# A change to a kernel

A Trainium2 kernel in Tile. Each change is traced through the code before it is run; then its result is given, and at the end why.

## The inputs

From the reference program:

~~~python
kernel_name = 'mk_hybrid_d1_jaxref_r4_895a68'
~~~

The reference program's inputs, by name, type and shape:

~~~text
L0_attn_a_x: float32 [2, 2048, 256]
L0_attn_a_wq: float32 [256, 256]
L0_attn_a_wk: float32 [256, 256]
L0_attn_a_wv: float32 [256, 256]
L0_attn_a_wo: float32 [256, 256]
L0_attn_b_Wqk: float32 [256, 512]
L0_attn_b_bqk: float32 [512]
L0_attn_b_Wgate: float32 [256, 16]
L0_attn_b_bgate: float32 [16]
L0_attn_b_Wproj: float32 [256, 256]
L0_attn_b_bproj: float32 [256]
L0_ffn_gate_w: float32 [8, 256]
L0_ffn_w1: float32 [8, 256, 256]
L0_ffn_w2: float32 [8, 256, 256]
~~~

## The kernel

This version passes the check below. Parts that the changes do not touch are left out, as marked.

~~~python
from contextlib import ExitStack
import concourse.bass as bass
import concourse.tile as tile
from concourse import mybir
from concourse._compat import with_exitstack
F32 = mybir.dt.float32
I32 = mybir.dt.int32
BF16 = mybir.dt.bfloat16
AF = mybir.ActivationFunctionType
ALU = mybir.AluOpType
AX = mybir.AxisListType
PSUM = bass.MemoryType.PSUM
DRAM = bass.MemoryType.DRAM
P = 128
B, S, D = 2, 2048, 256
N = B * S
NT = N // P
GT = 4
NG = NT // GT
GW = GT * P
BG = NG // B
NC = D // P
H, HD = 16, 16
HW = HD + 1
EPS_LN = 1e-5
EPS_ATTN = 1e-6
E, F = 8, 256
CAP = N // E
THRESHOLD = 0.9
XR = D + E
NROW = N + CAP
PAD = 256
# ... lines 33 to 41 left out
TOK = D4 + D + H
# ... lines 43 to 45 left out
def _constants():
# ... lines 47 to 49 left out
    parts, first, two, sel = {}, {}, {}, {}
# ... lines 51 to 89 left out
    at, all_parts, cols = {}, [], 0
# ... lines 91 to 96 left out
        at[place] = (begin, cols - begin)
    return np.ascontiguousarray(np.concatenate(all_parts, 1)), at
@with_exitstack
def hybrid_kernel(ctx: ExitStack, tc: tile.TileContext, x, wq, wk, wv, wo, wqk, bqk, wgate, bgate, wproj, bproj,
                  gate_wt, w1t, w2t, consts, out, at):
    nc = tc.nc
    cpool = ctx.enter_context(tc.tile_pool(name="const", bufs=1))
    xpool = ctx.enter_context(tc.tile_pool(name="x", bufs=1))
    dpool = ctx.enter_context(tc.tile_pool(name="dram", bufs=1, space=DRAM))
# ... lines 106 to 110 left out
    def part(t, name):
        o, n = at[name]
        return t[:, o : o + n]
    def weight(src, name, cols, queue, pool=cpool):
# ... lines 115 to 117 left out
    cst = constants(cpool, "parts", F32, nc.scalar)
    two = cpool.tile([P, at["two"][1]], BF16, name="cst_two")
    def con(name):
        return part(cst, name)
    ident = con("ident")
    ident_bf, mask_sb = part(two, "ident_bf"), part(two, "window")
    xt = x.rearrange("b s d -> (b s) d").rearrange("(g n p) d -> g p n d", p=P, n=GT)
    xg = []
# ... lines 126 to 130 left out
    zeros = cpool.tile([P, XR], F32, name="zeros")
# ... lines 132 to 149 left out
        for to, n in ((0, C4), (C4, P - C4)):
# ... lines 151 to 159 left out
    class Norm:
        def __init__(self, pool, xin, n=GT, tag=""):
            self.pool, self.xin, self.n, self.tag = pool, xin, n, tag
            self.stats = pool.tile([P, n, 6], F32, name="ln_stats", tag=f"ln_stats{tag}")
            self.mv = pool.tile([P, n, 2], F32, name="ln_mv", tag=f"ln_mv{tag}")
            self.rstd = pool.tile([P, n], F32, name="ln_rstd", tag=f"ln_rstd{tag}")
        def measure(self, i):
            nc.vector.bn_stats(self.stats[:, i, :], self.xin[:, i, :])
            nc.vector.bn_aggr(self.mv[:, i, :], self.stats[:, i, :])
        def scale(self):
            nc.vector.tensor_scalar_add(self.rstd, self.mv[:, :, 1], EPS_LN)
            nc.gpsimd.tensor_tensor(self.rstd, self.rstd, con("neg_half")[:, 0 : self.n], ALU.pow)
        def apply(self, xn, i):
            nc.vector.tensor_scalar(xn[:, i, 0:D], self.xin[:, i, :], self.mv[:, i, 0:1], self.rstd[:, i : i + 1],
                                    ALU.subtract, ALU.mult)
        def apply_scalar(self, xn, tiles):
            if tiles:
                shift = self.pool.tile([P, self.n], F32, name="ln_shift", tag=f"ln_shift{self.tag}")
                nc.vector.scalar_tensor_tensor(shift, self.mv[:, :, 0], -1.0, self.rstd, ALU.mult, ALU.mult)
            for i in tiles:
                nc.scalar.activation(xn[:, i, 0:D], self.xin[:, i, :], AF.Identity, bias=shift[:, i : i + 1],
                                     scale=self.rstd[:, i : i + 1])
    def transposed(pool, psum, xn, copies=None, n=GT):
        xnT = pool.tile([P, NC, GW], F32, name="xnT", tag="xnT")[:, :, 0 : n * P]
        for c in range(NC):
            pt = psum.tile([P, GW], F32, name="xnT_ps", tag="mm")[:, 0 : n * P]
# ... lines 186 to 192 left out
    def warm(psum, data, n):
        ps = psum.tile([P, D], F32, name="warm_ps", tag="mm")
        for _ in range(n):
            nc.tensor.matmul(ps, data[:, 0:P], data[:, 0:D], start=True, stop=True)
# ... lines 197 to 199 left out
    def measure(of, g, *tiles):
        if g in of:
            for i in tiles:
                of[g].norm.measure(i)
    def linear_attention(route):
        with ExitStack() as st:
            one = st.enter_context(tc.tile_pool(name="la_one", bufs=1))
            wk_sb, wq_sb = (weight(w, f"{n}_sb", D, nc.scalar, one) for w, n in ((wk, "wk"), (wq, "wq")))
            fst = constants(one, "first", F32, nc.scalar)
# ... lines 209 to 211 left out
            mm = st.enter_context(tc.tile_pool(name="la_mm", bufs=3, space=PSUM))
            sc = st.enter_context(tc.tile_pool(name="la_sc", bufs=1, space=PSUM))
            pkv = st.enter_context(tc.tile_pool(name="la_kv", bufs=1, space=PSUM))
            nil = zeros[:, 0:1].to_broadcast([P, GW])
            vms = []
            for n in range(3):
                vm = one.tile([P, 544], F32, name=f"vm{n}")
                nc.gpsimd.memset(vm, 0.0)
                vms.append(vm)
            groups, routes = {}, {}
            class Group:
                def __init__(self, g):
                    self.g, self.begun = g, {}
                    self.norm = Norm(pool, xg[g])
                def normalize(self, on_scalar=()):
                    self.xn = pool.tile([P, GT, XR], F32, name="la_xn", tag="xn", bufs=1)
                    for i in range(GT):
                        if i not in on_scalar:
                            self.norm.apply(self.xn, i)
                    self.norm.apply_scalar(self.xn, on_scalar)
                def transposes(self, copies="ACT"):
                    self.xnT = transposed(pool, mm, self.xn, copies)
                def project(self, w, hf):
                    ps = mm.tile([P, GW], F32, name="qk_ps", tag="mm")
                    for c in range(NC):
                        nc.tensor.matmul(ps, w[:, c, hf * P : (hf + 1) * P], self.xnT[:, c, :],
                                         start=(c == 0), stop=(c == NC - 1))
                    r = pool.tile([P, GW], F32, name="f_relu", tag="f_relu")
                    e = pool.tile([P, GW], F32, name="f_exp", tag="f_exp")
                    nc.scalar.activation(r, ps, AF.Relu)
                    nc.scalar.activation(e, ps, AF.Exp)
                    return r, e
                def feature(self, dst, of):
                    r, e = self.begun.pop(of)
                    nc.vector.scalar_tensor_tensor(dst, e, 1.0, r, ALU.min, ALU.add)
                def keys(self, hf):
                    if hf == 0:
                        self.kT = pool.tile([P, 2, GW], F32, name="kT", tag="kT")
                        self.z = pool.tile([P, 2, GW], F32, name="z", tag="z", bufs=1)
                        self.zl = pool.tile([P, 2], F32, name="z_last", tag="z_last")
                    self.begun["k"] = self.project(wk_sb, hf)
                def key_sums(self, hf):
                    self.feature(self.kT[:, hf, :], "k")
                    init = 0.0 if self.g % BG == 0 else groups[self.g - 1].zl[:, hf : hf + 1]
                    nc.vector.tensor_tensor_scan(self.z[:, hf, :], self.kT[:, hf, :], nil, init, ALU.add, ALU.add)
                    nc.gpsimd.tensor_copy(self.zl[:, hf : hf + 1], self.z[:, hf, GW - 1 : GW])
                def queries(self, hf):
                    if hf == 0:
                        self.qT = pool.tile([P, 2, GW], F32, name="qT", tag="qT", bufs=1)
                    self.begun["q"] = self.project(wq_sb, hf)
                def products(self, hf, engine=nc.gpsimd):
                    self.feature(self.qT[:, hf, :], "q")
                    engine.tensor_tensor(self.z[:, hf, :], self.qT[:, hf, :], self.z[:, hf, :], ALU.mult)
                def normalizers(self):
                    d_ps = mm.tile([P, P], F32, name="den_ps", tag="mm")
                    hr = part(fst, "head_rows").rearrange("p (h r) -> p h r", h=2)
                    for hf in range(2):
                        for i in range(GT):
                            nc.tensor.matmul(d_ps[32 * i : 32 * i + 32, :], hr[:, hf, :],
                                             self.z[:, hf, i * P : (i + 1) * P], start=(hf == 0), stop=(hf == 1))
                    self.den = pool.tile([P, P], F32, name="den", tag="den")
                    nc.vector.tensor_scalar_add(self.den, d_ps, EPS_ATTN)
                    nc.vector.reciprocal(self.den, self.den)
                def divide(self):
                    rh = part(fst, "row_heads").rearrange("p (i h c) -> p i h c", i=GT, h=2)
                    self.qd = qd = pool.tile([P, 2, GW], F32, name="qd", tag="qd")
                    r_ps = [mm.tile([P, GW], F32, name="rden_ps", tag="mm") for _ in range(2)]
                    for hf in range(2):
                        for i in range(GT):
                            nc.tensor.matmul(r_ps[hf][:, i * P : (i + 1) * P], rh[:, i, hf, :], self.den, start=True,
                                             stop=True)
                    for hf in range(2):
                        nc.vector.tensor_tensor(qd[:, hf, :], r_ps[hf], self.qT[:, hf, :], ALU.mult)
                def masked_queries(self, both=False):
                    self.qm = qm = pool.tile([P, 2, 2, GW], F32, name="qm", tag="qm")
                    for par in range(2):
                        o = at["parity"][0] + par
                        if par and both:
# ... lines 290 to 295 stand in the diff
            def finished(g, i):
                if g < NG - 1:
                    if i == 0:
                        routes[g] = route(g, mm)
                    routes[g].norm.measure(i)
                    done = routes[g] if i == GT - 1 else None
                else:
                    if i == 0:
                        end["xr"] = pool.tile([P, GT, XR], F32, name="xr_end", tag="xn", bufs=1)
                    if i % 2 == 0:
                        tails.append(route(g, mm, i, 2, end["xr"]))
                    tails[-1].norm.measure(i % 2)
                    done = tails[-1] if i % 2 else None
                if done:
                    done.store()
                    done.norm.scale()
            class Tile:
                def __init__(self, g, i):
                    self.g, self.i = g, i
                    self.tok = slice(i * P, (i + 1) * P)
                def scores(self):
                    own, tok = groups[self.g], self.tok
                    self.s_ps = s_ps = [sc.tile([P, 4, P], F32, name=f"s_ps{j}", tag=f"sc{j}") for j in range(4)]
                    for hf in range(2):
                        for j in range(4):
                            rows = slice(32 * j, 32 * j + 32)
                            nc.tensor.matmul(s_ps[j][:, 2 * hf : 2 * hf + 2, :], own.kT[rows, hf, tok],
                                             own.qm[rows, :, hf, tok], start=True, stop=True)
                def masks(self):
                    s_ps = self.s_ps
                    causal = part(fst, "causal").unsqueeze(1).to_broadcast([P, 4, P])
                    self.at_sb = []
                    for j in range(4):
                        a = pool.tile([P, 4, P], F32, name="a_sb", tag=f"a{j}")
                        if j == 3:
                            raw = pool.tile([P, 4, P], F32, name="a_raw", tag="a_raw")
                            nc.scalar.copy(raw, s_ps[j])
                            nc.gpsimd.tensor_tensor(a, raw, causal, ALU.mult)
                        else:
                            nc.vector.tensor_tensor(a, s_ps[j], causal, ALU.mult)
                        self.at_sb.append(a)
                def values(self):
                    own, tok = groups[self.g], self.tok
                    v_ps = mm.tile([P, D], F32, name="v_ps", tag="mm")
                    for c in range(NC):
                        nc.tensor.matmul(v_ps, own.xnT[:, c, tok], wv_sb[:, c, :], start=(c == 0), stop=(c == NC - 1))
                    self.vm = vm = vms[(self.g * GT + self.i) % 3]
                    for par in range(2):
# ... lines 344 to 349 stand in the diff
                    self.kt = pool.tile([P, NC, P], F32, name="k_tok", tag="k_tok")
                    nc.scalar.copy(self.kt, k_ps)
                def outputs(self):
                    g, i, vm = self.g, self.i, self.vm
                    qd = groups[g].qd
                    first = g % BG == 0 and i == 0
                    last = g % BG == BG - 1 and i == GT - 1
                    oT_ps = mm.tile([P, 2, P], F32, name="oT_ps", tag="mm")
                    if not first:
                        for hf in range(2):
                            nc.tensor.matmul(oT_ps[:, hf, :], carried["state"][:, hf, :], qd[:, hf, self.tok],
                                             start=(hf == 0), stop=False, skip_group_check=True)
                    for hf in range(2):
                        for par in range(2):
                            for j in range(4):
                                o = par * D + (4 * hf + j) * 32
                                nc.tensor.matmul(oT_ps[32 * j : 32 * j + 32, hf, :], vm[:, o : o + 32],
                                                 self.at_sb[j][:, 2 * hf + par, :],
                                                 start=(first and hf == 0 and par == 0), stop=(hf == 1 and par == 1),
                                                 skip_group_check=True)
                    self.oT = pool.tile([P, NC, P], F32, name="oT", tag="oT")
                    nc.scalar.copy(self.oT, oT_ps)
                    if not last:
                        if first:
                            carried["sums"] = pkv.tile([P, 2, P], F32, name="st_ps", tag="kv")
                        st_ps = carried["sums"]
                        pairs = vm.rearrange("p (a b) -> p a b", a=2)[:, :, 0:D].rearrange(
                            "p a (q s e) -> p q a s e", s=2, e=HD)[:, :, :, 0, :]
                        for hf in range(2):
                            nc.tensor.matmul(st_ps[:, hf, :].rearrange("p (q a e) -> p q a e", a=2, e=HD),
                                             self.kt[:, hf, :], pairs[:, 4 * hf : 4 * hf + 4, :, :],
                                             start=(first and hf == 0), stop=True, skip_group_check=True)
                        carried["state"] = state = spool.tile([P, 2, P], F32, name="state", tag="state")
                        nc.vector.tensor_tensor(state, st_ps,
                                                part(fst, "heads").unsqueeze(1).to_broadcast([P, 2, P]), ALU.mult)
                def project(self):
                    y_ps = mm.tile([P, D], F32, name="wo_ps", tag="mm")
                    for c in range(NC):
                        nc.tensor.matmul(y_ps, self.oT[:, c, :], wo_sb[:, c, :], start=(c == 0), stop=(c == NC - 1))
                    x = xg[self.g][:, self.i, :]
# ... lines 390 to 396 stand in the diff
                elif i == 2:
# ... lines 398 to 404 stand in the diff
                    call(groups, coming, "masked_queries")
                if i == 0:
                    call(routes, past - 1, "probabilities")
                    if coming + 1 < NG:
                        groups[behind] = Group(behind)
                    measure(groups, behind, 0, 1)
                elif i == 1:
# ... lines 412 to 422 stand in the diff
                    call(groups, coming, "keys", 0)
                elif i == 1:
                    call(routes, past, "normalize", range(GT))
                    call(groups, coming, "queries", 0)
# ... lines 427 to 445 stand in the diff
                    call(groups, coming, "keys", 1)
                elif i == 1:
                    call(groups, coming, "products", 0)
                    call(groups, coming, "queries", 1)
                    measure(groups, behind, 2)
                elif i == 2:
                    measure(groups, behind, 3)
                    if behind in groups:
                        groups[behind].norm.scale()
# ... lines 455 to 499 stand in the diff
                tails[1].pairs(nc.vector)
                tails[1].ranks()
    landed = mybir.DependencyInfo(mybir.DependencyClass.Sync, mybir.DependencyReason.DATA)
    order = mybir.DependencyInfo(mybir.DependencyClass.NoSync, mybir.DependencyReason.SCHED_ONLY)
    def router(st, acc, name):
        rows = dpool.tile([NROW, XR], F32, name=f"rows_{name}")
        for k in range(N, NROW, P):
            nc.sync.dma_start(out=rows[k : k + P, :], in_=zeros)
            nc.sync.dma_start(out=acc[k : k + P, :], in_=zeros[:, 0:D])
        acc_t = acc[0:N, :].rearrange("(g n p) d -> g p n d", p=P, n=GT)
        rows_t = rows[0:N, :].rearrange("(g n p) d -> g p n d", p=P, n=GT)
        pool = st.enter_context(tc.tile_pool(name=f"mr_{name}", bufs=1))
        score = pool.tile([P, 2, NT // 2, E], F32, name="score")
        class Route:
            def __init__(self, g, psum, first=0, n=GT, xr=None):
                self.g, self.psum, self.first, self.n, self.xr = g, psum, first, n, xr
                self.tiles = slice(first, first + n)
                self.norm = Norm(pool, xg[g][:, self.tiles, :], n, first or "")
            def store(self):
                nc.sync.dma_start(out=acc_t[self.g, :, self.tiles, :], in_=self.norm.xin)
            def normalize(self, on_scalar=()):
                if self.xr is None:
                    self.xr = pool.tile([P, GT, XR], F32, name="xr", tag="xr")
                self.xr = self.xr[:, self.tiles, :]
                for i in range(self.n):
                    if i not in on_scalar:
                        self.norm.apply(self.xr, i)
                self.norm.apply_scalar(self.xr, on_scalar)
            def transposes(self, copies=None):
                self.xnT = transposed(pool, self.psum, self.xr, copies, self.n)
            def logits(self):
                lt_ps = self.psum.tile([P, P], F32, name="lt_ps", tag="mm")[0 : 32 * self.n]
                for c in range(NC):
                    for i in range(self.n):
                        nc.tensor.matmul(lt_ps[32 * i : 32 * i + 32, :], gate_sb[:, c, :],
                                         self.xnT[:, c, i * P : (i + 1) * P], start=(c == 0), stop=(c == NC - 1))
                self.lt = pool.tile([P, P], F32, name="lt", tag="lt")[0 : 32 * self.n]
                nc.scalar.copy(self.lt, lt_ps)
            def probabilities(self):
                n = self.n
                l_ps = self.psum.tile([P, n, 32], F32, name="l_ps", tag="mm")
                nc.tensor.transpose(l_ps.rearrange("p i r -> p (i r)"), self.lt, ident[0 : 32 * n, 0 : 32 * n])
                l_ps = l_ps[:, :, 0:E]
                mx = pool.tile([P, n], F32, name="r_max", tag=f"r_max{n}")
                nc.vector.reduce_max(mx, l_ps, axis=AX.X)
                ex = pool.tile([P, n, E], F32, name="r_exp", tag=f"r_exp{n}")
                nc.vector.tensor_tensor(ex, l_ps, mx.unsqueeze(2).to_broadcast([P, n, E]), ALU.subtract)
                nc.scalar.activation(ex, ex, AF.Exp)
                self.ex = ex
            def normalized(self):
                ex, n = self.ex, self.n
                sums = pool.tile([P, n], F32, name="r_sum", tag=f"r_sum{n}")
                nc.vector.reduce_sum(sums, ex, axis=AX.X)
                nc.vector.reciprocal(sums, sums)
                self.pr = pool.tile([P, n, E], F32, name="probs", tag=f"probs{self.first or n}")
                nc.vector.tensor_tensor(self.pr, ex, sums.unsqueeze(2).to_broadcast([P, n, E]), ALU.mult)
                nc.gpsimd.tensor_copy(self.xr[:, :, D:XR], self.pr)
                nc.sync.dma_start(out=rows_t[self.g, :, self.tiles, :], in_=self.xr)
            def pairs(self, engine=nc.gpsimd):
                n = self.n
                mine = self.pr.unsqueeze(3).to_broadcast([P, n, E, E])
                theirs = self.pr.unsqueeze(2).to_broadcast([P, n, E, E])
                bef = pool.tile([P, GT, 2, E, E], F32, name="bef", tag="bef")[:, 0:n]
# ... lines 563 to 565 left out
                engine.tensor_tensor(tie.rearrange("p i a b -> p i (a b)"), tie.rearrange("p i a b -> p i (a b)"),
                                     con("earlier").unsqueeze(1).to_broadcast([P, n, E * E]), ALU.mult)
                engine.tensor_tensor(bef[:, :, 0], bef[:, :, 0], tie, ALU.add)
                engine.tensor_tensor(bef[:, :, 1], bef[:, :, 0], theirs, ALU.mult)
                self.bef = bef
            def ranks(self):
                both = pool.tile([P, GT, 2, E], F32, name="both", tag="both")[:, 0 : self.n]
                nc.vector.reduce_sum(both, self.bef, axis=AX.X)
                rank, front = both[:, :, 0, :], both[:, :, 1, :]
                nc.vector.tensor_scalar(front, front, THRESHOLD, -16.0, ALU.is_ge, ALU.mult)
                nc.vector.scalar_tensor_tensor(rank, rank, 1.0, self.pr, ALU.add, ALU.subtract)
                t = (self.g * GT + self.first) // 2
                half = score[:, :, t : t + self.n // 2, :].rearrange("p h t e -> p t h e")
                nc.vector.tensor_tensor(half, front.rearrange("p (t h) e -> p t h e", h=2),
                                        rank.rearrange("p (t h) e -> p t h e", h=2), ALU.subtract)
        return Route, rows, score
    def experts(acc, name, rows, score):
        with ExitStack() as st:
            pool = st.enter_context(tc.tile_pool(name=f"mx_{name}", bufs=2))
            one = st.enter_context(tc.tile_pool(name=f"mo_{name}", bufs=1))
            mm = st.enter_context(tc.tile_pool(name=f"mm_{name}", bufs=4, space=PSUM))
            yp = st.enter_context(tc.tile_pool(name=f"my_{name}", bufs=2, space=PSUM))
            sm = st.enter_context(tc.tile_pool(name=f"ms_{name}", bufs=2, space=PSUM))
# ... lines 589 to 592 left out
            r_ps = sm.tile([P, 2, P], F32, name="r_ps", tag="sm")
# ... lines 594 to 648 left out
            runs, masks = [], []
# ... lines 650 to 706 left out
                row = pool.tile([P, GT], F32, name="row", tag="row")
# ... lines 708 to 737 left out
            for e in range(E):
# ... lines 739 to 751 left out
                for b in range(GT):
# ... lines 753 to 758 left out
                    add = nc.gpsimd.indirect_dma_start(
# ... lines 760 to 763 left out
                    for other in added:
                        tc.add_manual_dep(add.ins, other.ins.name, landed, reason="sums of the expert before")
# ... lines 766 to 770 left out
    def windowed_attention(src, added, route):
        src_t = src[0:N, :].rearrange("(g n p) d -> g p n d", p=P, n=GT)
        with ExitStack() as st:
            one = st.enter_context(tc.tile_pool(name="wa_one", bufs=1))
            pool = st.enter_context(tc.tile_pool(name="wa", bufs=2))
            kpool = st.enter_context(tc.tile_pool(name="wa_k", bufs=2))
            mm = st.enter_context(tc.tile_pool(name="wa_mm", bufs=4, space=PSUM))
# ... lines 778 to 790 left out
            class Group:
                def __init__(self, g):
                    self.g, self.first = g, g % BG == 0
                    self.past = groups.get(g - 1)
                def begin(self):
                    self.norm = Norm(pool, xg[self.g])
                def normalize(self, on_scalar=()):
                    self.xn = pool.tile([P, GT, XR], F32, name="wa_xn", tag="xn", bufs=1)
                    for i in range(GT):
                        if i not in on_scalar:
                            self.norm.apply(self.xn, i)
                    self.norm.apply_scalar(self.xn, on_scalar)
# ... lines 803 to 805 left out
                def transposes(self, copies="ACT"):
                    self.xnT = transposed(pool, mm, self.xn, copies)
                    self.tk = kpool.tile([P, GT, TOK], F32, name="tk", tag="tk")
                    self.own = self.tk[:, :, D4 + C4 : D4 + D]
                def by_token(self, i):
                    ps = mm.tile([P, TOK], F32, name="tk_ps", tag="mm")
# ... lines 812 to 815 left out
                def by_channel(self, m):
                    ps = mm.tile([P, GW], F32, name="wqk_ps", tag="mm")
                    for c in range(NC):
                        nc.tensor.matmul(ps, wf_sb[:, c, m, :], self.xnT[:, c, :], start=(c == 0), stop=(c == NC - 1))
                    if m == 0:
                        self.qm = pool.tile([P, 2, GW], F32, name="wqm", tag="wqm")
                        for par in range(2):
                            o = at["parity_q"][0] + par
                            nc.scalar.activation(self.qm[:, par, :], ps, AF.Identity, bias=bq[:, par : par + 1],
                                                 scale=cst[:, o : o + 1])
                    else:
                        nc.scalar.activation(self.kT[:, PAD : PAD + GW], ps, AF.Identity, bias=bf_sb[:, 1:2])
                def keys_before(self):
                    self.kT = kpool.tile([P, PAD + GW], F32, name="wkT", tag="wkT")
# ... lines 830 to 833 left out
                def shifts(self, a=0, z=GT):
                    own, past = self.own, self.past
# ... lines 836 to 847 left out
                def values(self):
                    tk = self.tk
                    vm = vms[self.g % 3]
                    pairs = tk[:, :, D4 : D4 + C4].rearrange("p i (q s e) -> p i q s e", s=2, e=HD)
# ... lines 852 to 860 left out
                def gates_begin(self):
                    self.gl = gl = pool.tile([P, GT, H], F32, name="gl", tag="gl")
                    gm = pool.tile([P, GT], F32, name="gm", tag="gm")
                    logits = self.tk[:, :, D4 + D : TOK]
# ... lines 865 to 914 left out
            class Tile:
                def __init__(self, g, i):
                    self.g, self.i, self.t = g, i, (g % BG) * GT + i
                def scores(self):
                    i, t = self.i, self.t
                    kT, qm = groups[self.g].kT, groups[self.g].qm
# ... lines 921 to 950 left out
                def maxima(self):
# ... lines 952 to 957 left out
                    self.den = pool.tile([P, H4], F32, name="wden", tag="wden")
# ... lines 959 to 966 left out
                def transpose(self, k):
                    o, w = ((0, 3), (3, 4), (7, 2))[k]
                    skip = max(0, 2 - self.t) if k == 0 else max(0, 1 - self.t) if k == 1 else 0
                    ps = mm.tile([P, w, P], F32, name="pt_ps", tag="mm")
                    for n in range(skip, w):
                        nc.tensor.transpose(ps[:, n, :], self.pr[:, (o + n) * P : (o + n + 1) * P], ident)
                    pt = pool.tile([P, w, P], F32, name="pt", tag=f"pt{k}")
# ... lines 974 to 1018 left out
                def project(self):
                    y_ps = mm.tile([P, D], F32, name="pj_ps", tag="mm")
                    for c in range(NC):
                        nc.tensor.matmul(y_ps, self.cT[:, c, :], wproj_sb[:, c, :], start=(c == 0), stop=(c == NC - 1))
                    x = xg[self.g][:, self.i, :]
                    nc.vector.tensor_tensor(x, y_ps, x, ALU.add)
# ... lines 1025 to 1128 left out
            for g in range(NG):
                for n in ([slice(i, i + 1) for i in range(GT)] if g == 0 else [slice(0, GT)]):
                    load = nc.sync.dma_start(out=xg[g][:, n, :], in_=src_t[g, :, n, :])
                    for add in added:
                        tc.add_manual_dep(load.ins, add.ins.name, landed, reason="sums of the last expert")
            with tc.manual_schedule(engines=ORDERED):
                ready = one.tile([P, 1], F32, name="ready")
# ... lines 1136 to 1193 left out
        route, rows, score = router(st, mid, "a")
# ... lines 1195 to 1197 left out
        route, rows, score = router(st, out, "b")
# ... lines 1199 to 1207 left out
    consts, at = _constants()
# ... lines 1209 to 1226 left out
~~~

## The check

Each version is built for the chip and then run in the instruction-level simulator with its race detector on. The run must end, and the outputs must be finite and agree with the reference within bounds. A version can fail by a data race, a semaphore race, a deadlock, NaN or inf, wrong values, a read of memory that it has not written, or a refusal by the build. The simulator fills memory that was never written with NaN and refuses most reads of bytes that still belong to an earlier tile. Tile gives a tile its slot at its first write; tiles of one tag take their slots in the order in which the code first writes them, while other ready work may be reordered; a deadlock over slots is found when the kernel is built.

## Change 1, to the kernel above

~~~diff
--- before.py
+++ after.py
@@ -290,6 +290,78 @@
                             nc.vector.tensor_scalar(qm[:, par, :, :], self.qd, cst[:, o : o + 1], None, ALU.mult)
                         else:
                             nc.scalar.activation(qm[:, par, :, :], self.qd, AF.Copy, scale=cst[:, o : o + 1])
+            class Part:
+                def __init__(self, own, a, z):
+                    self.own, self.a, self.n = own, a, z - a
+                    self.cols = slice(a * P, z * P)
+                    self.norm = Norm(pool, xg[0][:, a:z, :], z - a, f"_from{a}")
+                def normalize(self, on_scalar):
+                    xn = self.own.xn[:, self.a : self.a + self.n, :]
+                    for i in range(self.n):
+                        if i not in on_scalar:
+                            self.norm.apply(xn, i)
+                    self.norm.apply_scalar(xn, on_scalar)
+                    self.xn = xn
+                def transposes(self):
+                    xnT = self.own.xnT[:, :, self.cols]
+                    for c in range(NC):
+                        pt = mm.tile([P, GW], F32, name="xnT_ps", tag="mm")[:, 0 : self.n * P]
+                        for i in range(self.n):
+                            nc.tensor.transpose(pt[:, i * P : (i + 1) * P], self.xn[:, i, c * P : (c + 1) * P], ident)
+                        if c:
+                            nc.vector.tensor_copy(xnT[:, c, :], pt)
+                        else:
+                            nc.scalar.copy(xnT[:, c, :], pt)
+                def project(self, name, hf, relu=nc.scalar):
+                    w = wk_sb if name == "k" else wq_sb
+                    ps = mm.tile([P, GW], F32, name="qk_ps", tag="mm")[:, 0 : self.n * P]
+                    for c in range(NC):
+                        nc.tensor.matmul(ps, w[:, c, hf * P : (hf + 1) * P], self.own.xnT[:, c, self.cols],
+                                         start=(c == 0), stop=(c == NC - 1))
+                    r = pool.tile([P, GW], F32, name="f_relu", tag="f_relu")[:, 0 : self.n * P]
+                    e = pool.tile([P, GW], F32, name="f_exp", tag="f_exp")[:, 0 : self.n * P]
+                    nc.scalar.activation(e, ps, AF.Exp)
+                    if relu is nc.vector:
+                        nc.vector.tensor_scalar(r, ps, 0.0, None, ALU.max)
+                    else:
+                        nc.scalar.activation(r, ps, AF.Relu)
+                    self.own.begun[name, hf] = r, e
+                def features(self, name, hf):
+                    to = self.own.kT if name == "k" else self.own.qT
+                    self.own.feature(to[:, hf, self.cols], (name, hf))
+                def key_sums(self, hf):
+                    z = self.own.sums
+                    init = z[:, hf, self.a * P - 1 : self.a * P] if self.a else 0.0
+                    nc.vector.tensor_tensor_scan(z[:, hf, self.cols], self.own.kT[:, hf, self.cols],
+                                                 zeros[:, 0:1].to_broadcast([P, self.n * P]), init, ALU.add, ALU.add)
+                def products(self):
+                    nc.vector.tensor_tensor(self.own.z[:, :, self.cols], self.own.qT[:, :, self.cols],
+                                            self.own.sums[:, :, self.cols], ALU.mult)
+                def normalizers(self):
+                    rows = 32 * self.n
+                    d_ps = mm.tile([P, P], F32, name="den_ps", tag="mm")[0:rows]
+                    hr = part(fst, "head_rows").rearrange("p (h r) -> p h r", h=2)
+                    for hf in range(2):
+                        for i in range(self.n):
+                            n = self.a + i
+                            nc.tensor.matmul(d_ps[32 * i : 32 * i + 32, :], hr[:, hf, :],
+                                             self.own.z[:, hf, n * P : (n + 1) * P], start=(hf == 0), stop=(hf == 1))
+                    self.den = pool.tile([P, P], F32, name="den", tag="den")[0:rows]
+                    nc.vector.tensor_scalar_add(self.den, d_ps, EPS_ATTN)
+                    nc.vector.reciprocal(self.den, self.den)
+                def divide(self, hf):
+                    rh = part(fst, "row_heads").rearrange("p (i h c) -> p i h c", i=GT, h=2)
+                    r_ps = mm.tile([P, GW], F32, name="rden_ps", tag="mm")[:, 0 : self.n * P]
+                    for i in range(self.n):
+                        rows = slice(32 * i, 32 * i + 32)
+                        nc.tensor.matmul(r_ps[:, i * P : (i + 1) * P], rh[rows, i, hf, :], self.den[rows], start=True,
+                                         stop=True)
+                    nc.vector.tensor_tensor(self.own.qd[:, hf, self.cols], r_ps, self.own.qT[:, hf, self.cols], ALU.mult)
+                def masked_queries(self, hf):
+                    qd, qm = (t[..., hf, self.cols] for t in (self.own.qd, self.own.qm))
+                    o = at["parity"][0]
+                    nc.scalar.activation(qm[:, 0], qd, AF.Copy, scale=cst[:, o : o + 1])
+                    nc.vector.tensor_scalar(qm[:, 1], qd, cst[:, o + 1 : o + 2], None, ALU.mult)
             carried = {"state": None, "sums": None}
             tails = []
             end = {}
@@ -344,6 +416,8 @@
                         to = vm[:, par * D : par * D + D].rearrange("p (q s e) -> p q s e", s=2, e=HD)
                         nc.scalar.copy(to[:, :, par, :],
                                        v_ps.rearrange("p (q s e) -> p q s e", s=2, e=HD)[:, :, par, :])
+                    if self.g % BG == BG - 1 and self.i == GT - 1:
+                        return
                     k_ps = mm.tile([P, NC, P], F32, name="kt_ps", tag="mm")
                     for hf in range(2):
                         nc.tensor.transpose(k_ps[:, hf, :], own.kT[:, hf, tok], ident)
@@ -390,7 +464,8 @@
                     nc.vector.tensor_tensor(x, y_ps, x, ALU.add)
             def slot(g, i, now, last):
                 coming, behind, past = g + 1, g + 2, g - 1
-                if now:
+                begun = g == i == 0
+                if not begun:
                     now.scores()
                 if i == 1:
                     call(groups, coming, "key_sums", 1)
@@ -398,7 +473,7 @@
                     call(groups, coming, "products", 1)
                 elif i == 3:
                     call(groups, coming, "divide")
-                if now:
+                if not begun:
                     now.masks()
                     now.values()
                 if i == 3:
@@ -412,11 +487,8 @@
                     call(routes, past - 1, "pairs")
                 elif i == 2:
                     call(routes, past - 1, "ranks")
-                elif g < NG - 1:
+                else:
                     call(groups, behind, "normalize")
-                else:
-                    routes[past].probabilities()
-                    tails[0].normalize()
                 if last:
                     last.outputs()
                 if i == 0:
@@ -427,19 +499,13 @@
                 elif i == 2:
                     call(routes, past, "transposes", "ACT")
                     call(groups, coming, "normalizers")
-                elif g < NG - 1:
+                else:
                     call(routes, past, "logits")
-                else:
-                    tails[0].transposes()
                 if last:
                     last.project()
                     finished(last.g, last.i)
                 if g == NG - 1 and i == 2:
                     routes[past].logits()
-                elif g == NG - 1 and i == 3:
-                    tails[0].logits()
-                    routes[past].normalized()
-                    routes[past].pairs()
                 if i == 0:
                     call(routes, past - 1, "normalized")
                     call(groups, coming, "key_sums", 0)
@@ -455,45 +521,97 @@
                 else:
                     call(groups, behind, "transposes")
             with tc.manual_schedule(engines=ORDERED):
-                warm(mm, zeros, 5)
+                ready = one.tile([P, 1], F32, name="la_ready")
+                nc.scalar.activation(ready, zeros[:, 0:1], AF.Exp)
+                warm(mm, zeros, 6)
                 own, then = (groups.setdefault(g, Group(g)) for g in range(2))
-                measure(groups, 0, *range(GT))
-                own.norm.scale()
-                own.normalize((1, 3))
-                own.transposes(None)
-                measure(groups, 1, 0, 1)
-                own.keys(0)
-                own.queries(0)
-                own.key_sums(0)
-                own.products(0)
-                own.keys(1)
-                own.queries(1)
-                measure(groups, 1, 2, 3)
+                own.xn = pool.tile([P, GT, XR], F32, name="la_xn", tag="xn", bufs=1)
+                own.xnT = pool.tile([P, NC, GW], F32, name="xnT", tag="xnT")
+                own.kT = pool.tile([P, 2, GW], F32, name="kT", tag="kT")
+                own.qT = pool.tile([P, 2, GW], F32, name="qT", tag="qT", bufs=1)
+                own.z = pool.tile([P, 2, GW], F32, name="z", tag="z", bufs=1)
+                own.sums = one.tile([P, 2, GW], F32, name="first_sums")
+                own.zl = own.sums[:, :, GW - 1]
+                own.qd = pool.tile([P, 2, GW], F32, name="qd", tag="qd")
+                own.qm = pool.tile([P, 2, 2, GW], F32, name="qm", tag="qm")
+                one_tile, others = Part(own, 0, 1), Part(own, 1, GT)
+                one_tile.norm.measure(0)
+                one_tile.norm.scale()
+                others.norm.measure(0)
+                one_tile.normalize(())
+                one_tile.transposes()
+                others.norm.measure(1)
+                others.norm.measure(2)
+                others.norm.scale()
+                for hf in range(2):
+                    one_tile.project("k", hf, nc.vector)
+                others.normalize(range(GT - 1))
+                for hf in range(2):
+                    one_tile.features("k", hf)
+                    one_tile.project("q", hf, nc.vector)
+                others.transposes()
+                for hf in range(2):
+                    one_tile.key_sums(hf)
+                    one_tile.features("q", hf)
+                others.project("k", 0)
+                one_tile.products()
+                others.project("k", 1)
+                one_tile.normalizers()
+                others.features("k", 0)
+                measure(groups, 1, 0)
+                for hf in range(2):
+                    one_tile.divide(hf)
+                    one_tile.masked_queries(hf)
+                others.features("k", 1)
+                others.project("q", 0)
+                first = Tile(0, 0)
+                first.scores()
+                others.key_sums(0)
+                others.project("q", 1)
+                others.key_sums(1)
+                for hf in range(2):
+                    others.features("q", hf)
+                others.products()
+                first.masks()
+                first.values()
+                others.normalizers()
+                measure(groups, 1, 1, 2, 3)
                 then.norm.scale()
-                own.key_sums(1)
-                own.products(1, nc.vector)
-                own.normalizers()
+                for hf in range(2):
+                    others.divide(hf)
+                    others.masked_queries(hf)
                 then.normalize(range(GT))
                 then.transposes()
-                own.divide()
-                own.masked_queries(True)
                 nc.gpsimd.dma_start(out=two, in_=consts[:, at["two"][0] : sum(at["two"])])
                 last = None
                 for g in range(NG):
-                    for i in range(GT):
-                        now = Tile(g, i)
+                    for i in range(GT - 1 if g == NG - 1 else GT):
+                        now = Tile(g, i) if g or i else first
                         slot(g, i, now, last)
                         last = now
+                now, before = Tile(NG - 1, GT - 1), routes[NG - 2]
+                now.scores()
+                now.masks()
+                last.outputs()
+                now.values()
+                before.probabilities()
+                now.outputs()
+                tails[0].normalize()
+                last.project()
+                before.normalized()
+                tails[0].transposes()
+                before.pairs()
+                finished(last.g, last.i)
+                now.project()
+                finished(now.g, now.i)
+                tails[0].logits()
                 tails[0].probabilities()
-                last.outputs()
-                last.project()
-                finished(last.g, last.i)
+                tails[1].normalize()
+                tails[1].transposes()
                 tails[0].normalized()
-                tails[1].normalize((0,))
-                routes[NG - 2].ranks()
-                tails[1].transposes()
+                before.ranks()
+                tails[1].logits()
                 tails[0].pairs(nc.vector)
-                tails[1].logits()
                 tails[1].probabilities()
                 tails[0].ranks()
                 tails[1].normalized()
~~~

### Trace

1. Hunks in order.
- Hunk 1 adds `Part`, which works on column ranges of group 0's tiles. It uses PSUM tag `mm` (3 slots) and SBUF tags `f_relu`, `f_exp`, `den`, `ln_*_from0`, `ln_*_from1`.
- Hunk 2 returns early from `values` on the last tile of a batch, so `k_ps` and `kt` are skipped.
- Hunks 3 and 4 skip `scores`, `masks` and `values` in slot (0,0).
- Hunks 5 and 6 take the tail calls out of slot (7,3).
- Hunk 7 adds `la_ready`, `first_sums` and a new prologue, stops the loop at (7,2), and writes the tail by hand.

2. Early return. `kt` is read only under `if not last:` in `outputs`. `last` is `g % BG == BG - 1 and i == GT - 1`, the same condition as the return. Tiles (3,3) and (7,3) never read `kt`.

3. Who writes group 0's columns? `one_tile` covers columns 0..127 and `others` covers 128..511.
- Both write `xn`, `xnT`, `kT`, `qT`, `sums`, `z`, `qd` and `qm`, for hf 0 and 1.
- `first.scores()` reads `kT` and `qm` at tokens 0..127, after `one_tile.masked_queries(1)`.
- `others.key_sums` takes `init` from column 127 of `sums`, which `one_tile.key_sums` wrote. `products` writes `z`, not `sums`, so column 127 still holds the sum.
- `zl = sums[:, :, 511]` has shape [128, 2], and group 1 slices `[:, hf:hf+1]` after `others.key_sums`.
- `qm[..., hf, cols]` gives [128, 2, n·128], so `qm[:, 0]` matches the shape of `qd`.

4. Do `f_relu` and `f_exp` slots deadlock? The pool's `bufs` line is left out. In the passing prologue, `keys(0)` and `queries(0)` both run before `key_sums(0)`; `z` and `qT` pass `bufs=1` of their own in the same pool, so likely at least two slots exist for a tag without it. The new order is:
- k0, k1, free k0, q0, free k1, q1.
- Free q0, free q1, others k0, others k1, free k0, free k1.
- Others q0, q1, free both.

At most two tiles are live at any point.

5. Other tags. The first `den` is last read in `one_tile.divide(1)`, before `others.normalizers()` writes the second. `xn` (bufs=1) is last read by `others.transposes()`, ahead of `then.normalize`. Every `mm` tile of `Part` is written and read inside one method. `s_ps` is held from `first.scores()` to `first.masks()` in its own pool.

6. `project` with a VectorE relu. ScalarE `Exp` and VectorE `max` both read `ps`, one bank. The Trainium skill, page "PSUM — Partial Sum Buffer", counts two readers on different engines as a collision. Tile serializes a same-bank pair of two engines within one tensor, and `ps` is one tensor. The read has one PSUM input and an SBUF output, which is legal.

7. `Part.normalizers`, n=3. The outputs sit at partitions 0, 32 and 64, one quadrant each. `start=(hf == 0)` clears only that quadrant's bits, and hf=1 accumulates. The reads cover rows 0..95, all of them written. For n=1 the rows are 0..31.

8. `Part.divide`, n=3, by hand. `r_ps` is one `mm` tile, [128, 512] fp32, which is 2 KiB per partition and so one bank.
- i=0: `rh[0:32, 0, hf, :]`, `den[0:32]`, output columns 0..127.
- i=1: `rh[32:64, 1, hf, :]`, `den[32:64]`, columns 128..255.
- i=2: `rh[64:96, 2, hf, :]`, `den[64:96]`, columns 256..383.

Each matmul has K=32 and 128 output partitions. The Trainium skill, page "TensorE: Matmul & The Clock Gate", takes the row tile from the operands' start partition and says matmuls in distinct row groups run concurrently. These three are row tiles 0, 32 and 64, and all write the four quadrants of one bank.

Is there anything that orders them? They write disjoint columns, and none reads another's output. Tile gives two TensorE instructions queue order only, and this is not enough across row tiles. The PSUM page says such writes into one bank and quadrant collide.

The old `divide` contracted over the whole `self.den`, K=128, so there was one tile position. `scores` uses row tiles but gives each j its own tile, `tag=f"sc{j}"`. No line in `Part.divide` separates the banks. The conflict therefore stands at `others.divide(0)`, between i=0 and i=1. `one_tile.divide` has one matmul per tile and is clear of it.

9. Values of `divide`. `den` row block i holds tile a+i, and `rh` is indexed by the local i at the same rows. The contents of `row_heads` are left out. The old K=128 use implies that block i selects rows 32i..32i+31, which fits this indexing.

10. Slot (0,0). `begun` skips three calls that `first` already made. `last` is None there. `first.outputs()` runs in slot (0,1), after tile (0,1)'s masks and values, which is the usual overlap. `vms` indices are 0 then 1. For g=7, `coming` and `behind` are 8 and 9. The body of `call` is left out, but it was already used with absent keys.

11. Tail. `tails[0]` is created in `finished(7,0)` during slot (7,1). It is stored and scaled in `finished(7,1)` during slot (7,2), before `tails[0].normalize()`. `routes[6].logits()` runs in slot (7,2).
- `xr_end` has tag `xn` and one slot. Group 7's `xn` was released long before.
- `xnT`: `tails[0]`'s tile is read by `logits` before `tails[1].transposes()`.
- `r_exp2`: `tails[0].normalized()` comes before `tails[1].probabilities()`.
- `bef`: `before.ranks()` comes before `tails[0].pairs`, and `tails[0].ranks()` before `tails[1].pairs`.
- `lt`: `before.probabilities()` comes before `tails[0].logits()`.
- `oT`: `now.outputs()` writes a second tile before `last.project()` reads the first, so two slots keep that write from waiting. The pool likely has at least two by step 4.
- `tails[1].normalize()` follows `finished(7,3)`, which scales it.

12. Space. `first_sums` adds 2·512·4 = 4096 bytes per partition, plus small norm tiles. The total cannot be formed from the printed lines. PSUM stays at 3+4+1 banks. `la_ready` reads `zeros`, whose fill is left out, and `warm` reads it too.

13. Weighing. Slots, first writes and tail order close in steps 2 to 7 and 10 to 11. An SBUF overflow from step 12 would come earlier, at build time, but nothing printed shows it. The row-tile writes in step 8 are unordered on every schedule and are met in the prologue at `others.divide(0)`. The forecast is a PSUM bank conflict, with a smaller chance that the builder refuses it first.

Verdict before the run: it fails with a data race (chance of passing: 22 in 100).

### Result

The version failed with a data race.

~~~text
PsumBankConflict: PSUM bank conflict (core 0): PE WRITE(rden_ps_367) and the earlier PE WRITE(rden_ps_367) both use PSUM bank 1, partitions 0-31, and nothing orders them: the earlier instruction is PE instruction #53 and engine PE is only synchronized with PE instructions through #52. PSUM collision: two Tensor Engine matmuls from different row tiles (stationary operands at SBUF partitions 0 and 32, tiling mode 32x128) write the same PSUM bank quadrant (partitions 0-127 and 0-127) without ordering. The PE array runs different row tiles of one tiling mode concurrently; on trn2 this is NRT error 1004 (PSUM_COLLISION) at 4 or more fp32 columns per matmul and silently wrong sums at 1-2 columns.
Prior Instruction I-368 :  PE Matmult wait:S[Activation_49]>=23 out=[dt.float32@rden_ps_367_set:[[512, 128], [1, 128]]] in=[dt.float32@den_356_set:[[128, 32], [1, 128]], dt.float32@cst_first_137_set+320:[[1344, 32], [1, 128]]] start_tensor_calc=True stop_tensor_calc=True tile_size=(32, 128) tile_position=(0, 0) 
Current Instruction I-369 :  PE Matmult out=[dt.float32@rden_ps_367_set+128:[[512, 128], [1, 128]]] in=[dt.float32@den_356_set+4096:[[128, 32], [1, 128]], dt.float32@cst_first_137_set+43584:[[1344, 32], [1, 128]]] start_tensor_calc=True stop_tensor_calc=True tile_size=(32, 128) tile_position=(32, 0) 
~~~

## Trying a fix

Step 8 found this fault: I-368 and I-369 are i=0 and i=1 of `others.divide(0)`, row tiles 0 and 32 in bank 1 through `rden_ps_367`. A repair must give every i one row tile; contracting all of `self.den`, as the old `divide` did, supplies that without further banks.

~~~diff
--- before.py
+++ after.py
@@ -354,6 +354,5 @@
                     r_ps = mm.tile([P, GW], F32, name="rden_ps", tag="mm")[:, 0 : self.n * P]
                     for i in range(self.n):
-                        rows = slice(32 * i, 32 * i + 32)
-                        nc.tensor.matmul(r_ps[:, i * P : (i + 1) * P], rh[rows, i, hf, :], self.den[rows], start=True,
+                        nc.tensor.matmul(r_ps[:, i * P : (i + 1) * P], rh[0 : 32 * self.n, i, hf, :], self.den, start=True,
                                          stop=True)
                     nc.vector.tensor_tensor(self.own.qd[:, hf, self.cols], r_ps, self.own.qT[:, hf, self.cols], ALU.mult)
~~~

With n=3 all three matmuls start at partition 0 with K=96, so queue order suffices for their shared bank; n=1 keeps K=32. Rows 0..95 of `den` are written. The values rest on `row_heads` being zero outside block i, which is likely because the old `divide` contracted 128 rows with the same slices. Slots and space are unchanged. The larger risk is a later fault that the early stop hid, perhaps in the hand-written tail. Chance of passing: 86 in 100.

The patched version passed the check.

The run confirms that one row tile per `divide` ends the conflict and that the outputs agree with the reference, on the simulator, not a chip. Zeros outside each block of `row_heads` were a guess at left-out lines. The patch cures the fault and gives up the 32-row contraction for `others`; `one_tile` keeps it. "A repair must give every i one row tile" is too strong: a separate PSUM tile per i would also do.

## Why change 1 failed

The rule is in the Trainium skill, page "PSUM — Partial Sum Buffer": different row tiles may not access one PSUM bank at the same time, and software has to keep them apart. Disjoint columns do not help.

Before the change, `Group.divide` was protected by contracting all 128 rows, and `scores` by one tile per j.

On trn2, 128 fp32 columns per matmul is above the 4 at which error 1004 is raised, so a run on a chip would end with that error when the writes overlap (not run).

The trace in hindsight. The forecast was right. Step 8 decided it: it named the row tiles, the single bank and the pair of matmuls before the run.

The result settles the doubts of steps 12 and 13: the kernel built, so `first_sums` fit, the builder did not refuse the matmuls, and no slot deadlock was found, as steps 4, 5 and 11 expected.

Steps 4 and 11 inferred two slots from a left-out `bufs` line. Step 9 rested on the unprinted `row_heads`, step 10 on the unprinted `call`, step 12 on the unprinted fill of `zeros`. The patched version keeps those uses of slots, `call` and `zeros`, and passed. It relies on `row_heads` more than the failing version did, since its contraction for `others` also takes in rows outside block i.

To carry over. When a change slices matmul operands to partition blocks that fall in different row tiles, check whether the outputs share a PSUM tile: different row tiles writing one bank and quadrant can collide even at disjoint columns. TensorE queue order does not separate them; a wait between them or a PSUM tile for each row tile does.
